# A change to a kernel

A Trainium2 kernel in raw Bass. Each change is traced through the code before it is run; then its result is given, and at the end why.

## The inputs

From the reference program:

~~~python
kernel_name = 'mk_decoder_preln_d2_seqx_r8_5553f2'
~~~

The reference program's inputs, by name, type and shape:

~~~text
x: float32 [16, 128, 128]
ctx_768: float32 [16, 128, 96]
L0_attn_w_qkv: float32 [128, 384]
L0_attn_w_out: float32 [128, 128]
L0_attn_b_out: float32 [128]
L0_xattn_Wq: float32 [128, 128]
L0_xattn_bq: float32 [128]
L0_xattn_Wk: float32 [96, 128]
L0_xattn_bk: float32 [128]
L0_xattn_Wv: float32 [96, 128]
L0_xattn_bv: float32 [128]
L0_xattn_Wo: float32 [128, 128]
L0_xattn_bo: float32 [128]
L0_ffn_Wg: float32 [128, 8]
L0_ffn_bg: float32 [8]
L0_ffn_W1: float32 [8, 128, 512]
L0_ffn_b1: float32 [8, 512]
L0_ffn_W2: float32 [8, 512, 128]
L0_ffn_b2: float32 [8, 128]
L1_attn_Wq: float32 [128, 1024]
L1_attn_Wkv: float32 [128, 2048]
L1_attn_Wo: float32 [1024, 128]
L1_xattn_Wv: float32 [64, 128]
L1_xattn_bv: float32 [64]
L1_xattn_Wt: float32 [64, 96]
L1_xattn_bt: float32 [64]
L1_ffn_w_gate: float32 [352, 128]
L1_ffn_w_up: float32 [352, 128]
L1_ffn_w_down: float32 [128, 352]
~~~

## The kernel

This version passes the check below. Parts that the changes do not touch are left out, as marked.

~~~python
from contextlib import ExitStack
import concourse.bass as bass
from concourse import mybir
F32 = mybir.dt.float32
F32R = mybir.dt.float32r
BF16 = mybir.dt.bfloat16
ALU = mybir.AluOpType
ACT = mybir.ActivationFunctionType
AX = mybir.AxisListType
B = 16
S = 128
D = 128
C = 96
E = 8
H = 16
HD = D // H
NG = 4
# ... lines 18 to 21 left out
def wait(eng, sem, t, per=1, plus=0):
    value = per * t + plus
    if isinstance(value, int) and value <= 0:
        return
    eng.wait_ge(sem, value)
# ... lines 27 to 35 left out
def valid(t, count):
    return not isinstance(t, int) or 0 <= t < count
def loop_staged(eng, count, step, ahead=2, behind=1):
# ... lines 39 to 54 left out
def give_back(nc, *stages):
    nc.all_engine_barrier()
    nc.clear_and_free_semaphores([x for s in stages for x in s.values()])
    nc.all_engine_barrier()
def load_block(nc, M, d):
    with ExitStack() as ctx:
        s = semaphores(nc, "load", "x consts cleared stats aggr mv")
        with nc.Block() as block:
            @block.sync
            def _(sp):
                for q in range(4):
                    sp.dma_start(M.x[:, 4 * q:4 * q + 4, :],
                                 d["x"][4 * q:4 * q + 4].rearrange("b p d -> p b d")).then_inc(s["x"], 16)
                sp.wait_ge(s["x"], 64)
            @block.scalar
            def _(act):
                act.dma_start(M.ident[:, :], d["ident"]).then_inc(s["consts"], 16)
                act.dma_start(M.signs[:, :], d["signs"]).then_inc(s["consts"], 16)
                act.wait_ge(s["consts"], 32)
            @block.gpsimd
            def _(pool):
                nc.gpsimd.memset(M.ones[:, :], 1.0).then_inc(s["cleared"], 1)
                nc.gpsimd.memset(M.head_ones[:, :], 0.0).then_inc(s["cleared"], 1)
                for p in range(2):
                    nc.gpsimd.memset(M.kxx[p][:, :, :, :].bitcast(F32), 0.0).then_inc(s["cleared"], 1)
                    nc.gpsimd.memset(M.qxx[p][:, :, :, :].bitcast(F32), 0.0).then_inc(s["cleared"], 1)
                    nc.gpsimd.memset(M.v_exp[p][:, :, :], 0.0).then_inc(s["cleared"], 1)
                pool.wait_ge(s["cleared"], 8)
                nc.gpsimd.memset(diagonal(M.head_ones[:, :].rearrange("p (g c) -> p g c", g=1)), 1.0).then_inc(s["cleared"], 1)
                pool.wait_ge(s["cleared"], 9)
            @block.vector
            def _(dve):
                dve.wait_ge(s["x"], 64)
                with dve.Fori(0, B) as t:
                    wait(dve, s["aggr"], t)
                    nc.vector.bn_stats(M.stats[:, :], M.x[:, t, :]).then_inc(s["stats"], 1)
                    wait(dve, s["stats"], t, plus=1)
                    rest(dve, M)
                    nc.vector.bn_aggr(M.mv1[:, :], M.stats[:, :]).then_inc(s["aggr"], 1)
                    wait(dve, s["aggr"], t, plus=1)
                    nc.vector.tensor_copy(M.mv[:, t, :], M.mv1[:, :]).then_inc(s["mv"], 1)
                dve.wait_ge(s["mv"], B)
def scales_block(nc, M, tag):
    with ExitStack() as ctx:
        s = semaphores(nc, tag, "var root done")
        with nc.Block() as block:
            @block.vector
            def _(dve):
                nc.vector.tensor_scalar(M.rstd[:, :, 0], M.mv[:, :, 1], EPS_LN, None, ALU.add).then_inc(s["var"], 1)
                dve.wait_ge(s["root"], 1)
                nc.vector.reciprocal(M.rstd[:, :, 0], M.root[:, :]).then_inc(s["done"], 1)
                dve.wait_ge(s["done"], 1)
            @block.scalar
            def _(act):
                act.wait_ge(s["var"], 1)
                nc.scalar.activation(M.root[:, :], M.rstd[:, :, 0], ACT.Sqrt).then_inc(s["root"], 1)
def layer0_attention(nc, M, d, tag, cross):
# ... lines 112 to 118 stand in the diff
        wk = sb("wk", [KC, NG, 128])
        wv = sb("wv", [KC, D])
        wo = sb("wo", [D, D])
        bo = sb("bo", [1, D])
        bq = sb("bq", [1, NG, 128])
        xn, xt = sb("xn", [S, D]), sb("xt", [D, S])
        cb, ct = sb("cb", [S, C]), sb("ct", [C + 1, S])
        q_hi, k_hi = sb("q_hi", [128, NG, S], F32R), sb("k_hi", [128, NG, S], F32R)
        qx = [sb(f"qx{p}", [128, NG, S], F32R) for p in range(2)]
        kx = [sb(f"kx{p}", [128, NG, S], F32R) for p in range(2)]
        row = [sb(f"row{p}", [128, H * S], F32R) for p in range(2)]
        side = sb("side", [128, S], F32R)
        sidef = sb("sidef", [128, S])
        upper = sb("upper", [128, NG * S], BF16)
# ... lines 133 to 135 left out
        mt = sb("mt", [H, S], F32R)
        mt_lo = sb("mt_lo", [H, S], F32R)
        lt, lt_hi, lt_lo = sb("lt", [H, S]), sb("lt_hi", [H, S], F32R), sb("lt_lo", [H, S], F32R)
        probs = [sb(f"probs{p}", [S, NG, NG * S]) for p in range(2)]
        rden, on = sb("rden", [128, S]), sb("on", [128, S])
        kxx, qxx, v_exp, ones, x, ident = M.kxx, M.qxx, M.v_exp, M.ones, M.x, M.ident
        floor = M.floor
# ... lines 143 to 148 stand in the diff
            def _(sp):
                sp.dma_start(wq[:, :, :], d[tag + "_wq"]).then_inc(s["weights"], 16)
                sp.dma_start(wk[:, :, :], d[tag + "_wk"]).then_inc(s["weights"], 16)
                sp.dma_start(wv[:, :], d[tag + "_wv"]).then_inc(s["weights"], 16)
                sp.dma_start(wo[:, :], d[tag + "_wo"]).then_inc(s["weights"], 16)
                sp.dma_start(bo[:, :], d[tag + "_bo"]).then_inc(s["weights"], 16)
                if cross:
                    sp.dma_start(bq[:, :, :], d[tag + "_bq"]).then_inc(s["weights"], 16)
                    sp.dma_start(sidef[:, :], d["two_rows"]).then_inc(s["weights"], 16)
                else:
                    sp.dma_start(sidef[:, :], d["causal_side"]).then_inc(s["weights"], 16)
                    sp.dma_start(upperf[:, :], d["causal_upper"]).then_inc(s["weights"], 16)
# ... lines 161 to 171 stand in the diff
                        r = slice(32 * j, 32 * j + 32)
                        sp.dma_start(kxx[p][r, :, j, :].bitcast(F32), kx[p][r, :, :].bitcast(F32)).then_inc(s["kxx"], 16)
                def spread_rows(t, p):
                    wait(sp, s["mt"], t, plus=1)
                    sp.dma_start(row[p][ROW:ROW + 1, :].bitcast(F32), mt[:, :].bitcast(F32)).then_inc(s["row"], 16)
                    if cross:
                        wait(sp, s["mt_lo"], t, plus=1)
                        sp.dma_start(row[p][1:2, :].bitcast(F32), mt_lo[:, :].bitcast(F32)).then_inc(s["row"], 16)
                        wait(sp, s["lt_lo"], t, plus=1)
                        sp.dma_start(floor[p][0:1, :].bitcast(F32), lt_hi[:, :].bitcast(F32)).then_inc(s["lrow"], 16)
                        sp.dma_start(floor[p][1:2, :].bitcast(F32), lt_lo[:, :].bitcast(F32)).then_inc(s["lrow"], 16)
                sp.wait_ge(s["masks"], MASKS)
                if cross:
                    load_context(0)
                def step(t, p):
# ... lines 187 to 203 stand in the diff
                        nc.tensor.transpose(misc[0:C, 0:S], cb[:, :], ident[:, :]).then_inc(s["ct_ps"], 1)
                def queries(t):
                    wait(pe, s["xt"], t, plus=1)
                    wait(pe, s["kx"], t)
                    for g in range(NG):
                        o = qk_bank[:, g * S:(g + 1) * S]
                        mm = nc.tensor.matmul(o, wq[:, g, :], xt[:, :], start=True, stop=not cross)
# ... lines 211 to 223 stand in the diff
                    mm.then_inc(s["k_ps"], 1)
                def maxima(t, p, g):
                    if g == 0:
                        wait(pe, s["kxx"], t, per=64, plus=64)
                    wait(pe, s["maxed"], t, per=NG, plus=g - 1)
                    o = smax_bank[g % 2]
                    mm = nc.tensor.matmul(o[:, :], qx[p][:, g, :], kxx[p][:, g, :, :], start=True, stop=cross)
                    if not cross:
# ... lines 232 to 241 stand in the diff
                        wait(pe, s["maxed"], t, per=NG, plus=NG)
                    nc.tensor.transpose(misc[0:H, 0:S], m[:, :], ident[:, :]).then_inc(s["mt_ps"], 1)
                def scores(t, p, g):
                    if g == 0:
                        wait(pe, s["qxx"], t, per=64, plus=64)
                        wait(pe, s["row"], t, per=32 if cross else 16, plus=32 if cross else 16)
                        if cross:
                            wait(pe, s["lrow"], t, per=32, plus=32)
                    wait(pe, s["probs"], t, per=NG, plus=g - 1)
                    o = st_bank[g % 2]
                    nc.tensor.matmul(o[:, :], kx[p][:, g, :], qxx[p][:, g, :, :], start=True, stop=False)
                    nc.tensor.matmul(o[:, :], side[:, :], row[p][:, g * 512:(g + 1) * 512],
                                     start=False, stop=True).then_inc(s["st_ps"], 1)
                    if cross:
# ... lines 256 to 309 stand in the diff
                        nc.scalar.activation(ct[0:C, :], misc[0:C, 0:S], ACT.Copy).then_inc(s["ct"], 1)
                def high_queries(t):
                    wait(act, s["q_ps"], t, plus=1)
                    wait(act, s["qx"], t)
                    nc.scalar.activation(q_hi[:, :, :], qk_bank[:, :], ACT.Copy).then_inc(s["q_hi"], 1)
                def high_keys(t):
                    wait(act, s["k_ps"], t, plus=1)
                    wait(act, s["kx"], t)
                    nc.scalar.activation(k_hi[:, :, :], qk_bank[:, :], ACT.Copy).then_inc(s["k_hi"], 1)
                def exps(t, p, g):
                    wait(act, s["pv"], t, plus=-1)
                    wait(act, s["st_ps"], t, per=NG, plus=g + 1)
                    nc.scalar.activation(probs[p][:, g, :], st_bank[g % 2][:, :], ACT.Exp, scale=SCALE0).then_inc(s["probs"], 1)
                def turn_maxima(t):
                    wait(act, s["mt_ps"], t, plus=1)
                    wait(act, s["row"], t, per=32 if cross else 16)
                    nc.scalar.activation(mt[:, :], misc[0:H, 0:S], ACT.Copy).then_inc(s["mt"], 1)
                    if cross:
                        wait(act, s["lt_lo"], t)
                        nc.scalar.activation(lt[:, :], misc[0:H, 0:S], ACT.Exp, bias=M.minus_clamp[0:H, :],
                                             scale=SCALE0).then_inc(s["lt"], 1)
                        wait(act, s["lt"], t, plus=1)
# ... lines 332 to 345 stand in the diff
                    if valid(t, B):
# ... lines 347 to 352 stand in the diff
                grouped = lambda b: b[:, :].rearrange("p (g s) -> p g s", g=NG)
                def normalise(t):
                    wait(dve, s["xt_ps"], t)
                    nc.vector.tensor_scalar(xn[:, :], x[:, t, :], M.mv[:, t, 0:1], M.rstd[:, t, :],
                                            ALU.subtract, ALU.mult).then_inc(s["xn"], 1)
# ... lines 358 to 374 stand in the diff
                    mx = m_raw if cross else m
                    if g == 0:
                        wait(dve, s["m_clip" if cross else "mt_ps"], t)
                    wait(dve, s["smax_ps"], t, per=NG, plus=g + 1)
                    nc.vector.tensor_reduce(mx[:, 4 * g:4 * g + 4], smax_bank[g % 2][:, :].rearrange("p (j k) -> p j k", j=4),
                                            AX.X, ALU.max, negate=True).then_inc(s["maxed"], 1)
                    if cross and g == NG - 1:
                        wait(dve, s["maxed"], t, per=NG, plus=NG)
                        wait(dve, s["mt_ps"], t)
                        nc.vector.tensor_scalar(m[:, :], m_raw[:, :], CLAMP / SCALE0, -CLAMP / SCALE0,
                                                ALU.min, ALU.max).then_inc(s["m_clip"], 1)
                def turn_maxima(t):
                    wait(dve, s["lt"], t, plus=1)
                    wait(dve, s["row"], t, per=32)
                    nc.vector.tensor_tensor(mt_lo[:, :], misc[0:H, 0:S], mt[:, :].bitcast(F32), ALU.subtract).then_inc(s["mt_lo"], 1)
                    wait(dve, s["lt_hi"], t, plus=1)
                    wait(dve, s["lrow"], t, per=32)
                    nc.vector.tensor_tensor(lt_lo[:, :], lt[:, :], lt_hi[:, :].bitcast(F32), ALU.subtract).then_inc(s["lt_lo"], 1)
                def clip(t, p, g):
                    wait(dve, s["probs"], t, per=NG, plus=g + 1)
                    wait(dve, s["l_ps"], t, per=NG, plus=g + 1)
                    nc.vector.scalar_tensor_tensor(probs[p][:, g, :], probs[p][:, g, :], 1.0, l_bank[:, :],
                                                   ALU.min, ALU.max).then_inc(s["clipped"], 1)
                def finish(t):
                    wait(dve, s["pv"], t, plus=1)
                    nc.vector.reciprocal(rden[:, :], pv_bank[:, S:2 * S]).then_inc(s["rden"], 1)
                    wait(dve, s["rden"], t, plus=1)
                    wait(dve, s["y_ps"], t)
                    nc.vector.tensor_tensor(on[:, :], pv_bank[:, 0:S], rden[:, :], ALU.mult).then_inc(s["o_norm"], 1)
                def residual(t):
                    wait(dve, s["y_ps"], t, plus=1)
                    nc.vector.tensor_tensor(x[:, t, :], x[:, t, :], misc[:, 0:D], ALU.add).then_inc(s["x_done"], 1)
                    wait(dve, s["x_done"], t, plus=1)
                    row_statistics(nc, M, dve, s, t)
# ... lines 409 to 411 left out
                for p in range(2):
                    if cross:
                        nc.vector.memset(row[p][:, :].bitcast(F32), 0.0).then_inc(s["masks"], 1)
                        nc.vector.memset(floor[p][:, :].bitcast(F32), 0.0).then_inc(s["masks"], 1)
                    else:
                        nc.vector.tensor_scalar(row[p][:, :].rearrange("p (h q) -> p h q", h=H),
                                                ident[:, :].rearrange("p (a q) -> p a q", a=1).broadcast_to([S, H, S]),
                                                -BIG, None, ALU.mult).then_inc(s["masks"], 1)
                if cross:
                    nc.vector.memset(ct[C:C + 1, :], 1.0).then_inc(s["masks"], 1)
                    nc.vector.memset(M.minus_clamp[:, :], -CLAMP).then_inc(s["masks"], 1)
                else:
                    nc.vector.tensor_scalar(upper[:, :].rearrange("p (j k) -> p j k", j=4),
                                            upperf[:, :].rearrange("p (a k) -> p a k", a=1).broadcast_to([S, 4, S]),
# ... lines 426 to 449 stand in the diff
                        expand_values(t + 2, p)
                    if valid(t + 3, B):
                        normalise(t + 3)
                loop_staged(dve, B, step)
                dve.wait_ge(s["mv"], B)
    M.mv, M.mv_next = M.mv_next, M.mv
    return s
# ... lines 457 to 459 left out
def gate_block(nc, M, d):
    with ExitStack() as ctx:
        sb = lambda n, shape, dt=F32: ctx.enter_context(nc.sbuf_tensor(f"gate_{n}", shape, dt))
        s = semaphores(nc, "gate", """load w2 xn xt_ps xt hi lo logit_ps logits step exps sel_ps selt b2_ps x_done
            w_hi w_lo""")
        wg, bg, b2, falling = sb("wg", [D, E]), sb("bg", [1, E]), sb("b2", [E, D]), sb("falling", [S, E])
        xn, xt = [sb(f"xn{j}", [S, D]) for j in range(4)], sb("xt", [D, 4 * S])
# ... lines 467 to 472 left out
        with nc.Block() as block:
            @block.sync
            def _(sp):
                for n, t in (("gate_wg", wg), ("gate_bg", bg), ("gate_b2", b2), ("falling", falling)):
                    sp.dma_start(t[:, :], d[n]).then_inc(s["load"], 16)
                sp.dma_start(M.w1[:, :, :], d["w1"]).then_inc(s["w2"], 16)
                sp.dma_start(M.w2[:, :, :, :], d["w2"]).then_inc(s["w2"], 16)
                sp.dma_start(M.b1[:, :, :], d["b1"]).then_inc(s["w2"], 16)
                sp.wait_ge(s["w2"], 48)
            @block.gpsimd
            def _(pool):
                pass
            @block.tensor
            def _(pe):
                pe.wait_ge(s["load"], 64)
                with pe.Fori(0, NB) as q:
                    wait(pe, s["hi"], q)
                    wait(pe, s["lo"], q)
                    for j in range(4):
                        wait(pe, s["xn"], q, per=4, plus=j + 1)
                        nc.tensor.transpose(turn[:, j * S:(j + 1) * S], xn[j][:, :], M.ident[:, :]).then_inc(s["xt_ps"], 1)
                    wait(pe, s["xt"], q, plus=1)
                    wait(pe, s["logits"], q)
                    for j in range(4):
                        o = logit_bank[:, j * E:(j + 1) * E]
                        nc.tensor.matmul(o, xt[:, j * S:(j + 1) * S], wg[:, :], start=True, stop=False)
                        mm = nc.tensor.matmul(o, M.ones[0:1, 0:S], bg[:, :], start=False, stop=True)
                    mm.then_inc(s["logit_ps"], 1)
                pe.wait_ge(s["step"], 19)
                with pe.Fori(0, NB) as q:
                    wait(pe, s["x_done"], q, per=4)
                    wait(pe, s["selt"], q)
                    for j in range(4):
                        wait(pe, s["xn"], q, per=4, plus=4 * NB + j + 1)
                        nc.tensor.transpose(selt_bank[0:E, j * S:(j + 1) * S], xn[j][:, 0:E], M.ident[:, :]).then_inc(s["sel_ps"], 1)
                    wait(pe, s["selt"], q, plus=1)
                    for j in range(4):
                        mm = nc.tensor.matmul(b2_bank[:, j * S:(j + 1) * S], selt[:, j * S:(j + 1) * S], b2[:, :], start=True, stop=True)
                    mm.then_inc(s["b2_ps"], 1)
            @block.scalar
            def _(act):
                with act.Fori(0, NB) as q:
                    wait(act, s["xt_ps"], q, per=4, plus=4)
                    wait(act, s["logit_ps"], q)
                    nc.scalar.activation(xt[:, :], turn[:, :], ACT.Copy).then_inc(s["xt"], 1)
                    nc.scalar.activation(M.xt_hi[:, q, :], turn[:, :], ACT.Copy).then_inc(s["hi"], 1)
# ... lines 519 to 521 left out
                nc.scalar.activation(M.w1_hi[:, :, :], M.w1[:, :, :], ACT.Copy).then_inc(s["w_hi"], 1)
                with act.Fori(0, NB) as q:
                    wait(act, s["sel_ps"], q, per=4, plus=4)
                    wait(act, s["b2_ps"], q)
                    nc.scalar.activation(selt[:, :], selt_bank[0:E, :], ACT.Copy).then_inc(s["selt"], 1)
            @block.vector
            def _(dve):
                with dve.Fori(0, NB) as q:
                    wait(dve, s["xt_ps"], q, per=4)
                    for j in range(4):
                        nc.vector.tensor_scalar(xn[j][:, :], M.x[:, 4 * q + j, :], M.mv[:, 4 * q + j, 0:1],
                                                M.rstd[:, 4 * q + j, :], ALU.subtract, ALU.mult).then_inc(s["xn"], 1)
# ... lines 534 to 574 left out
                dve.wait_ge(s["xt_ps"], 4 * NB)
                with dve.Fori(0, NB) as q:
                    for j in range(4):
                        wait(dve, s["sel_ps"], q, per=4, plus=0)
                        V.tensor_copy(xn[j][:, 0:E], M.sel[:, 4 * q + j, :]).then_inc(s["xn"], 1)
                    wait(dve, s["b2_ps"], q, plus=1)
                    for j in range(4):
                        V.tensor_tensor(M.x[:, 4 * q + j, :], M.x[:, 4 * q + j, :], b2_bank[:, j * S:(j + 1) * S], ALU.add).then_inc(s["x_done"], 1)
                dve.wait_ge(s["x_done"], B)
                dve.wait_ge(s["w_lo"], 1)
def expert_block(nc, M, d):
    with ExitStack() as ctx:
        sb = lambda n, shape, dt=F32: ctx.enter_context(nc.sbuf_tensor(f"experts_{n}", shape, dt))
        s = semaphores(nc, "experts", "up h down x_done stats aggr mv")
# ... lines 589 to 591 left out
        with nc.Block() as block:
            @block.tensor
            def _(pe):
                def up(q, e):
                    for c in range(4):
                        wait(pe, s["h"], q, per=4 * E, plus=4 * e + c - 3)
                        o, w = up_bank[c], slice(c * 128, (c + 1) * 128)
# ... lines 599 to 601 left out
                def down(q, e):
                    wait(pe, s["h"], q, per=4 * E, plus=4 * e + 4)
                    wait(pe, s["x_done"], q, per=4 * E, plus=4 * e - 4)
                    for j in range(4):
                        for c in range(4):
                            mm = nc.tensor.matmul(down_bank[e % 2][:, j * S:(j + 1) * S], h[e % 2][:, c, j * S:(j + 1) * S],
                                                  M.w2[:, e, c, :], start=(c == 0), stop=(c == 3))
                    mm.then_inc(s["down"], 1)
# ... lines 610 to 636 left out
            def _(dve):
                def take(q, e):
                    wait(dve, s["down"], q, per=E, plus=e + 1)
                    for j in range(4):
                        if e > 0:
                            wait(dve, s["x_done"], q, per=4 * E, plus=4 * e + j - 3)
# ... lines 643 to 652 left out
    M.mv, M.mv_next = M.mv_next, M.mv
def turn_block(nc, M, tag, write):
    with ExitStack() as ctx:
        s = semaphores(nc, tag, "xn xt_ps out")
        xn = [ctx.enter_context(nc.sbuf_tensor(f"{tag}_xn{p}", [S, D], F32)) for p in range(2)]
        with nc.Block() as block:
            @block.vector
            def _(dve):
                def pair(t0):
                    for p in range(2):
                        t = t0 + p
                        wait(dve, s["xt_ps"], t0, plus=p - 1)
                        nc.vector.tensor_scalar(xn[p][:, :], M.x[:, t, :], M.mv[:, t, 0:1], M.rstd[:, t, :],
                                                ALU.subtract, ALU.mult).then_inc(s["xn"], 1)
                pairs(dve, B, pair)
            @block.tensor
            def _(pe):
                def pair(t0):
                    for p in range(2):
                        wait(pe, s["xn"], t0, plus=p + 1)
                        wait(pe, s["out"], t0, plus=p - 1)
                        nc.tensor.transpose(M.bank[p][:, 0:S], xn[p][:, :], M.ident[:, :]).then_inc(s["xt_ps"], 1)
                pairs(pe, B, pair)
            @block.scalar
            def _(act):
                def pair(t0):
                    for p in range(2):
                        wait(act, s["xt_ps"], t0, plus=p + 1)
                        nc.scalar.activation(write(t0 + p), M.bank[p][:, 0:S], ACT.Copy).then_inc(s["out"], 1)
                pairs(act, B, pair)
def batch_attention(nc, M, d):
    with ExitStack() as ctx:
# ... lines 685 to 687 left out
        PAIR, HB = H // 2, 64
# ... lines 689 to 695 left out
        row = [sb(f"row{p}", [128, H * S], F32R) for p in range(2)]
# ... lines 697 to 699 left out
        m, mt = sb("m", [S, H]), sb("mt", [H, S], F32R)
        probs = sb("probs", [S, H, S])
        rden, on = sb("rden", [128, 4 * S]), sb("on", [128, PAIR, S])
        xt, yt = M.xt_all, M.yt_all
        smax_bank, st_bank, ring, o_bank, den_bank = M.bank[0:2], M.bank[2:4], (M.bank[4], M.bank[7]), M.bank[5], M.bank[6]
        G = 16
        with nc.Block() as block:
# ... lines 707 to 719 left out
            def _(pool):
                for p in range(2):
                    nc.gpsimd.memset(qe[p][:, :, :, :], 0.0).then_inc(s["masks"], 1)
                with pool.Fori(0, G) as t:
                    wait(pool, s["proj"], t, per=6)
                    nc.gpsimd.tensor_copy(xg[:, :], xt[:, bass.ds(8 * t, 8), :]).then_inc(s["xg"], 1)
            @block.tensor
            def _(pe):
                def project(t, p):
                    wait(pe, s["xg"], t, plus=1)
                    for half in range(2):
# ... lines 731 to 734 left out
                        for r in range(4):
                            mm = nc.tensor.matmul(ring[half][:, r * S:(r + 1) * S], wq[:, 4 * half + r, :], xg[:, :], start=True, stop=True)
                        mm.then_inc(s["proj"], 1)
                    for half in range(2):
                        wait(pe, s["qe"], t, per=4, plus=2 * half + 2)
                        for r in range(4):
                            mm = nc.tensor.matmul(ring[half][:, r * S:(r + 1) * S], wk[:, 4 * half + r, :], xg[:, :], start=True, stop=True)
# ... lines 742 to 746 left out
                def maxima(t, p):
                    wait(pe, s["qb"], t, plus=1)
                    wait(pe, s["kb"], t, plus=1)
                    for g in range(4):
                        wait(pe, s["red"], t, per=4, plus=g - 1)
                        for j in range(4):
                            h = 4 * g + j
                            mm = nc.tensor.matmul(smax_bank[g % 2][:, j * S:(j + 1) * S], qb[:, h // 2, h % 2, :], kb[:, h // 2, :],
                                                  start=True, stop=True)
                        mm.then_inc(s["smax_ps"], 1)
                def turn_maxima(t, p):
                    wait(pe, s["vt"], t, per=2, plus=2)
                    wait(pe, s["maxed"], t, plus=1)
                    nc.tensor.transpose(ring[0][0:H, 0:S], m[:, :], M.ident[:, :]).then_inc(s["mt_ps"], 1)
                def scores(t, p):
# ... lines 762 to 772 left out
                def values(t, p, half):
                    wait(pe, s["probs"], t, per=4, plus=2 * half + 2)
                    wait(pe, s["on"], t, per=2, plus=half)
                    for bank, weights in ((o_bank, vt[p]), (den_bank, None)):
                        for r in range(4):
                            for j in range(2):
                                h = 8 * half + 2 * r + j
                                w = M.ones[:, 0:HB] if weights is None else weights[:, h * HB:(h + 1) * HB]
                                mm = nc.tensor.matmul(bank[HB * j:HB * j + HB, r * S:(r + 1) * S], w, probs[:, h, :], start=True, stop=True)
                    mm.then_inc(s["pv"], 1)
                def result(t, p, more):
                    wait(pe, s["on"], t, per=2, plus=2)
                    if more:
                        wait(pe, s["vt"], t, per=2, plus=4)
                    for r in range(PAIR):
                        mm = nc.tensor.matmul(ring[1][:, 0:S], wo[:, r, :], on[:, r, :], start=(r == 0), stop=(r == PAIR - 1))
                    mm.then_inc(s["y_ps"], 1)
# ... lines 790 to 795 left out
                def step(t, p):
                    project(t + 1, 1 - p)
                    scores(t, p)
                    maxima(t + 1, 1 - p)
                    values(t, p, 0)
                    turn_maxima(t + 1, 1 - p)
                    values(t, p, 1)
                    result(t, p, True)
# ... lines 804 to 810 left out
            def _(act):
# ... lines 812 to 825 left out
                def turn_maxima(t, p):
                    wait(act, s["mt_ps"], t, plus=1)
                    wait(act, s["row"], t, per=16)
                    nc.scalar.activation(mt[:, :], ring[0][0:H, 0:S], ACT.Copy).then_inc(s["mt"], 1)
                def result(t, p):
                    wait(act, s["y_ps"], t, plus=1)
                    nc.scalar.activation(yt[:, bass.ds(8 * t, 8), :], ring[1][:, 0:S].rearrange("p (s i) -> p s i", i=B),
                                         ACT.Copy).then_inc(s["y"], 1)
# ... lines 834 to 837 left out
                def step(t, p):
                    queries(t + 1, 1 - p)
                    exps(t, p)
                    turn_maxima(t + 1, 1 - p)
                    result(t, p)
# ... lines 843 to 847 left out
            def _(dve):
# ... lines 849 to 862 left out
                def maxima(t, p):
# ... lines 864 to 874 left out
                    nc.vector.tensor_reduce(m[:, :], mx[:, :, :], AX.X, ALU.max, negate=True).then_inc(s["maxed"], 1)
# ... lines 876 to 892 left out
                def step(t, p):
                    operands(t + 1, 1 - p)
                    maxima(t + 1, 1 - p)
                    finish(t, p, 0)
                    finish(t, p, 1)
# ... lines 898 to 901 left out
def back_block(nc, M, tag):
    with ExitStack() as ctx:
        s = semaphores(nc, tag, "y_ps x_done stats aggr mv part")
        part = [ctx.enter_context(nc.sbuf_tensor(f"{tag}_part{p}", [D, S], F32)) for p in range(2)]
        with nc.Block() as block:
            @block.scalar
            def _(act):
                def pair(t0):
                    for p in range(2):
                        wait(act, s["y_ps"], t0, plus=p - 1)
                        nc.scalar.activation(part[p][:, :], M.yt_all[:, :, t0 + p], ACT.Copy).then_inc(s["part"], 1)
                pairs(act, B, pair)
            @block.tensor
            def _(pe):
                def pair(t0):
                    for p in range(2):
                        wait(pe, s["part"], t0, plus=p + 1)
                        wait(pe, s["x_done"], t0, plus=p - 1)
                        nc.tensor.transpose(M.bank[p][:, 0:D], part[p][:, :], M.ident[:, :]).then_inc(s["y_ps"], 1)
                pairs(pe, B, pair)
            @block.vector
            def _(dve):
                def pair(t0):
                    for p in range(2):
                        t = t0 + p
                        wait(dve, s["y_ps"], t0, plus=p + 1)
                        nc.vector.tensor_tensor(M.x[:, t, :], M.x[:, t, :], M.bank[p][:, 0:D], ALU.add).then_inc(s["x_done"], 1)
                        wait(dve, s["x_done"], t0, plus=p + 1)
                        row_statistics(nc, M, dve, s, t)
                pairs(dve, B, pair)
                dve.wait_ge(s["mv"], B)
    M.mv, M.mv_next = M.mv_next, M.mv
# ... lines 934 to 940 left out
    nc.vector.tensor_copy(M.mv_next[:, t, :], M.mv1[:, :]).then_inc(s["mv"], 1)
    wait(dve, s["mv"], t, plus=1)
def cosine_block(nc, M, d):
    with ExitStack() as ctx:
# ... lines 945 to 950 left out
        xn, xt, cb, ct = sb("xn", [S, D]), sb("xt", [D, S]), sb("cb", [S, C]), sb("ct", [C, S])
# ... lines 952 to 958 left out
            def _(sp):
                for n, t in (("cos_wv", wv), ("cos_wt", wt), ("cos_bias", bias)):
                    sp.dma_start(t[:, :], d[n]).then_inc(s["load"], 16)
                def context(t, p):
                    wait(sp, s["ct_ps"], t, plus=-1)
                    sp.dma_start(cb[p][:, :], d["ctx"][t, :, :]).then_inc((s["cload0"], s["cload1"])[p], 16)
                loop(sp, lambda: context(0, 0), lambda t, p: context(t + 1, 1 - p), lambda t, p: None)
# ... lines 966 to 970 left out
                    nc.tensor.transpose(x_bank[:, 0:S], xn[p][:, :], M.ident[:, :]).then_inc(s["xt_ps"], 1)
# ... lines 972 to 991 left out
                def step(t, p):
                    front(t + 1, 1 - p)
                    back(t, p)
# ... lines 995 to 1015 left out
                def step(t, p):
                    front(t + 1, 1 - p)
                    back(t, p)
# ... lines 1019 to 1034 left out
                    nc.vector.tensor_tensor(M.x[:, t, :], M.x[:, t, :], cosine[p][:, :], ALU.add).then_inc(s["x_done"], 1)
                    wait(dve, s["x_done"], t, plus=1)
                    row_statistics(nc, M, dve, s, t)
                def step(t, p):
                    front(t + 1, 1 - p)
                    back(t, p)
# ... lines 1041 to 1044 left out
    M.mv, M.mv_next = M.mv_next, M.mv
# ... lines 1046 to 1060 left out
I = 352
IC = (128, 128, 96)
def fp4_rows_block(nc, M, d):
    with ExitStack() as ctx:
# ... lines 1065 to 1067 left out
        xn, a, sign, tmp = (sb(n, [S, B * D]) for n in ("xn", "a", "sign", "tmp"))
# ... lines 1069 to 1073 left out
        with nc.Block() as block:
            @block.sync
            def _(sp):
                sp.dma_start(w[:, :, :], d["mlp_w"]).then_inc(s["load"], 16)
                sp.dma_start(wd[:, :], d["mlp_wd"]).then_inc(s["load"], 16)
# ... lines 1079 to 1115 left out
            def _(pe):
                pe.wait_ge(s["step"], 20)
                for n in range(2):
                    at = 0
                    for c, rows in enumerate(IC):
                        k = (3 * n + c) * D
                        mm = nc.tensor.transpose(M.bank[n][:, at:at + rows], wq[0:rows, k:k + D], M.ident[0:rows, 0:rows])
# ... lines 1123 to 1125 left out
                for c, rows in enumerate(IC):
                    if rows < 128:
                        nc.tensor.transpose(M.bank[2][:, c * D:(c + 1) * D], dq[:, 0:128], M.ident[:, :])
                    mm = nc.tensor.transpose(M.bank[2][0:rows, c * D:(c + 1) * D], dq[:, at:at + rows], M.ident[:, :])
                    at += rows
                mm.then_inc(s["turned"], 1)
def mlp_block(nc, M, d, out):
    with ExitStack() as ctx:
        sb = lambda n, shape, dt=F32: [ctx.enter_context(nc.sbuf_tensor(f"mlp_{n}{p}", shape, dt)) for p in range(2)]
        s = semaphores(nc, "mlp", """xcopy xt_ps xt gate_ps up_ps silu h parts step ht_ps ht y_ps x_done out""")
        xs, xt, g, h, a, sign = sb("xs", [S, D]), sb("xt", [D, S]), sb("g", [S, I]), sb("h", [S, I]), sb("a", [S, I]), sb("sign", [S, I])
# ... lines 1137 to 1141 left out
        with nc.Block() as block:
            @block.gpsimd
            def _(pool):
                def copy(t, p):
                    wait(pool, s["xt_ps"], t, plus=-1)
                    nc.gpsimd.tensor_copy(xs[p][:, :], M.xq[:, t, :]).then_inc(s["xcopy"], 1)
                loop_pairs(pool, B, lambda: copy(0, 0), lambda t, p: copy(t + 1, 1 - p), lambda t, p: None)
            @block.tensor
            def _(pe):
# ... lines 1151 to 1153 left out
                    nc.tensor.transpose(x_bank[:, 0:S], xs[p][:, :], M.ident[:, :]).then_inc(s["xt_ps"], 1)
# ... lines 1155 to 1158 left out
                def back(t, p):
# ... lines 1160 to 1162 left out
                    for c, rows in enumerate(IC):
                        mm = nc.tensor.transpose(ht_bank[0:rows, c * S:(c + 1) * S], hq[p][:, at:at + rows], M.ident[:, :])
# ... lines 1165 to 1168 left out
                    for c, rows in enumerate(IC):
                        mm = nc.tensor.matmul(y_bank[:, 0:D], ht[p][0:rows, c, :], M.down_w[0:rows, c, :], start=(c == 0), stop=(c == 2))
                    mm.then_inc(s["y_ps"], 1)
                def step(t, p):
                    front(t + 1, 1 - p)
                    back(t, p)
# ... lines 1175 to 1197 left out
                def step(t, p):
                    front(t + 1, 1 - p)
                    middle(t + 1, 1 - p)
                    back(t, p)
# ... lines 1202 to 1220 left out
                    nc.vector.tensor_tensor(M.x[:, t, :], M.x[:, t, :], y_bank[:, 0:D], ALU.add).then_inc(s["x_done"], 1)
                def step(t, p):
                    gate(t + 1, 1 - p)
                    quantise(t, p)
                    back(t, p)
# ... lines 1226 to 1230 left out
            def _(sp):
                for q in range(4):
                    sp.wait_ge(s["x_done"], 4 * q + 4)
                    sp.dma_start(out[4 * q:4 * q + 4].rearrange("b p d -> p b d"),
                                 M.x[:, 4 * q:4 * q + 4, :]).then_inc(s["out"], 16)
                sp.wait_ge(s["out"], 64)
# ... lines 1237 to 1241 left out
            def _(sp):
                for q in range(4):
                    sp.dma_start(out[4 * q:4 * q + 4].rearrange("b p d -> p b d"),
                                 M.x[:, 4 * q:4 * q + 4, :]).then_inc(s["out"], 16)
                sp.wait_ge(s["out"], 64)
class Memory:
    pass
def build(nc, d, out, stop=99):
    M = Memory()
    with ExitStack() as ctx:
        sb = lambda n, shape, dt=F32: ctx.enter_context(nc.sbuf_tensor(n, shape, dt))
        M.bank = [ctx.enter_context(nc.psum_tensor(f"bank{i}", [128, 512], F32)) for i in range(8)]
        M.x = sb("x", [S, B, D])
        M.scrap = sb("scrap", [1, 1])
        M.stats, M.mv1 = sb("stats", [S, 6]), sb("mv1", [S, 2])
        M.mv, M.mv_next = sb("mv_a", [S, B, 2]), sb("mv_b", [S, B, 2])
        M.root, M.rstd = sb("root", [S, B]), sb("rstd", [S, B, 1])
        M.ident = sb("ident", [128, 128])
        M.signs = sb("signs", [128, 2])
        M.ones = sb("ones", [128, 128])
        M.head_ones = sb("head_ones", [128, 128])
# ... lines 1263 to 1318 left out
def layout(i):
    import numpy as np
    row = np.arange(128)
# ... lines 1322 to 1345 left out
    HB = 64
# ... lines 1347 to 1363 left out
~~~

## The check

Each version is built for the chip and then run in the instruction-level simulator with its race detector on. The run must end, and the outputs must be finite and agree with the reference within bounds. A version can fail by a data race, a semaphore race, a deadlock, NaN or inf, wrong values, a read of memory that it has not written, or a refusal by the build. The simulator fills memory that was never written with NaN and refuses most reads of bytes that still belong to an earlier tile. The race detector takes semaphore waits and drains, with what follows from them, as order. Queue order serves between TensorE's matmuls and transposes, except in the row-tile case below; on another engine it does not order a compute instruction's write after an earlier compute instruction's read, whatever the distance. It also counts as data races, when nothing orders them, two engines on one PSUM bank and 32-partition quadrant, reads included; two matmuls from different row tiles of one tiling mode into one bank and quadrant; and two Pool instructions in which different Q7 cores both read or both write the same 16 partitions, the cores being counted from each operand's start partition. A wait on an engine's compute instruction covers its earlier compute instructions. Most reads of SBUF or PSUM bytes last written under another tensor's name are refused, padding included.

## Change 1, to the kernel above

~~~diff
--- before.py
+++ after.py
@@ -112,7 +112,7 @@
     with ExitStack() as ctx:
         sb = lambda n, shape, dt=F32: ctx.enter_context(nc.sbuf_tensor(f"{tag}_{n}", shape, dt))
         s = semaphores(nc, tag, """weights masks xn xt_ps xt q_ps q_hi qx qxx k_ps k_hi kx kxx v_ps v_exp
-            smax_ps maxed m_clip mt_ps mt mt_hi mt_lo row st_ps probs pv rden o_norm y_ps x_done stats aggr mv
+            smax_ps maxed m_clip mt_ps mt mt_hi mt_lo row st_ps probs weighted pv rden o_norm y_ps x_done stats aggr mv
             cload ct_ps ct lt_hi lt_lo lt lrow l_ps clipped""")
         KC = C + 1 if cross else D
         wq = sb("wq", [D, NG, 128])
@@ -143,6 +143,8 @@
         MASKS = 7 if cross else 5
         smax_bank, st_bank, qk_bank, pv_bank, l_bank, misc = (
             M.bank[0:2], M.bank[2:4], M.bank[4], M.bank[5], M.bank[6], M.bank[7])
+        xt_bank = misc if cross else l_bank
+        kv = ct if cross else xt
         ROW = 0 if cross else S - 1
         with nc.Block() as block:
             @block.sync
@@ -161,11 +163,6 @@
                 def load_context(t):
                     wait(sp, s["ct_ps"], t)
                     sp.dma_start(cb[:, :], d["ctx"][t, :, :]).then_inc(s["cload"], 16)
-                def spread_queries(t, p):
-                    wait(sp, s["qx"], t, plus=1)
-                    for j in range(4):
-                        r = slice(32 * j, 32 * j + 32)
-                        sp.dma_start(qxx[p][r, :, j, :].bitcast(F32), qx[p][r, :, :].bitcast(F32)).then_inc(s["qxx"], 16)
                 def spread_keys(t, p):
                     wait(sp, s["kx"], t, plus=1)
                     for j in range(4):
@@ -187,17 +184,27 @@
                     if valid(t + 1, B):
                         spread_rows(t + 1, 1 - p)
                     if valid(t + 2, B):
-                        spread_queries(t + 2, p)
                         spread_keys(t + 2, p)
                     if cross and valid(t + 3, B):
                         load_context(t + 3)
                 loop_staged(sp, B, step)
+            @block.gpsimd
+            def _(pool):
+                def spread_queries(t, p):
+                    wait(pool, s["qx"], t, plus=1)
+                    for j in range(4):
+                        r = slice(32 * j, 32 * j + 32)
+                        pool.dma_start(qxx[p][r, :, j, :].bitcast(F32), qx[p][r, :, :].bitcast(F32)).then_inc(s["qxx"], 16)
+                def step(t, p):
+                    if valid(t + 2, B):
+                        spread_queries(t + 2, p)
+                loop_staged(pool, B, step)
             @block.tensor
             def _(pe):
                 def turn_x(t):
                     wait(pe, s["xn"], t, plus=1)
-                    wait(pe, s["x_done"], t, plus=-2)
-                    nc.tensor.transpose(misc[:, 0:S], xn[:, :], ident[:, :]).then_inc(s["xt_ps"], 1)
+                    wait(pe, s["v_exp"], t)
+                    nc.tensor.transpose(xt_bank[:, 0:S], xn[:, :], ident[:, :]).then_inc(s["xt_ps"], 1)
                     if cross:
                         wait(pe, s["cload"], t, per=16, plus=16)
                         wait(pe, s["xt"], t, plus=1)
@@ -211,13 +218,13 @@
                         if cross:
                             mm = nc.tensor.matmul(o, bq[:, g, :], ones[0:1, 0:S], start=False, stop=True)
                     mm.then_inc(s["q_ps"], 1)
-                def keys_values(t):
-                    if cross:
-                        wait(pe, s["ct"], t, plus=1)
-                    kv = ct if cross else xt
+                def project_values(t):
                     if valid(t - 1, B):
                         wait(pe, s["lt_lo" if cross else "mt"], t)
                     nc.tensor.matmul(misc[:, 0:D], kv[:, :], wv[:, :], start=True, stop=True).then_inc(s["v_ps"], 1)
+                def keys(t):
+                    if cross:
+                        wait(pe, s["ct"], t, plus=1)
                     wait(pe, s["qx"], t, plus=1)
                     for g in range(NG):
                         mm = nc.tensor.matmul(qk_bank[:, g * S:(g + 1) * S], wk[:, g, :], kv[:, :], start=True, stop=True)
@@ -232,10 +239,7 @@
                         mm = nc.tensor.matmul(o[:, :], identb[:, :], upper[:, :], start=False, stop=True)
                     mm.then_inc(s["smax_ps"], 1)
                 def turn_maxima(t):
-                    if valid(t + 1, B):
-                        wait(pe, s["ct" if cross else "xt"], t, plus=2)
-                    else:
-                        wait(pe, s["x_done"], t, plus=-1)
+                    wait(pe, s["x_done"], t, plus=-1)
                     if cross:
                         wait(pe, s["m_clip"], t, plus=1)
                     else:
@@ -256,54 +260,65 @@
                         wait(pe, s["clipped"], t, per=NG, plus=g)
                         nc.tensor.matmul(l_bank[:, :], side[:, :], floor[p][:, g * 512:(g + 1) * 512],
                                          start=True, stop=True).then_inc(s["l_ps"], 1)
-                def values(t, p):
-                    wait(pe, s["v_exp"], t, plus=1)
-                    wait(pe, s["clipped" if cross else "probs"], t, per=NG, plus=NG)
-                    wait(pe, s["o_norm"], t)
-                    for part in range(2):
-                        for j in range(4):
-                            for g in range(NG):
-                                w = v_exp[p][:, 4 * g + j, :] if part == 0 else M.head_ones[:, 32 * j:32 * j + 32]
-                                mm = nc.tensor.matmul(pv_bank[32 * g:32 * g + 32, part * S:(part + 1) * S], w,
-                                                      probs[p][:, g, j * S:(j + 1) * S], start=(j == 0), stop=(j == 3))
-                    mm.then_inc(s["pv"], 1)
+                def values(t, p, part):
+                    if part == 0:
+                        wait(pe, s["v_exp"], t, plus=1)
+                        wait(pe, s["clipped" if cross else "probs"], t, per=NG, plus=NG)
+                        wait(pe, s["o_norm"], t)
+                    for j in range(4):
+                        for g in range(NG):
+                            w = v_exp[p][:, 4 * g + j, :] if part == 0 else M.head_ones[:, 32 * j:32 * j + 32]
+                            mm = nc.tensor.matmul(pv_bank[32 * g:32 * g + 32, part * S:(part + 1) * S], w,
+                                                  probs[p][:, g, j * S:(j + 1) * S], start=(j == 0), stop=(j == 3))
+                    mm.then_inc(s["pv" if part else "weighted"], 1)
                 def result(t):
                     wait(pe, s["o_norm"], t, plus=1)
-                    if valid(t + 2, B):
-                        wait(pe, s["v_exp"], t, plus=3)
+                    if valid(t + 3, B):
+                        wait(pe, s["ct" if cross else "xt"], t, plus=4)
+                    else:
+                        wait(pe, s["v_exp"], B)
+                        wait(pe, s["lt_lo" if cross else "mt"], min(t + 2, B))
                     nc.tensor.matmul(misc[:, 0:D], on[:, :], wo[:, :], start=True, stop=False)
                     nc.tensor.matmul(misc[:, 0:D], ones[0:1, 0:S], bo[:, :], start=False, stop=True).then_inc(s["y_ps"], 1)
                 pe.wait_ge(s["weights"], 16 * 7)
                 pe.wait_ge(s["masks"], MASKS)
                 def step(t, p):
-                    for g in range(NG):
-                        if valid(t + 1, B):
-                            maxima(t + 1, 1 - p, g)
-                        if g == 1 and valid(t - 1, B):
-                            result(t - 1)
-                        if g >= 2 and valid(t, B):
-                            scores(t, p, g - 2)
                     if valid(t + 2, B):
                         turn_x(t + 2)
-                    if valid(t + 1, B):
-                        turn_maxima(t + 1)
+                    if valid(t, B):
+                        scores(t, p, 0)
+                        scores(t, p, 1)
+                    if valid(t - 1, B):
+                        result(t - 1)
                     if valid(t, B):
                         scores(t, p, 2)
                     if valid(t + 2, B):
                         queries(t + 2)
                     if valid(t, B):
                         scores(t, p, 3)
+                    if valid(t + 1, B):
+                        maxima(t + 1, 1 - p, 0)
+                        maxima(t + 1, 1 - p, 1)
                     if valid(t + 2, B):
-                        keys_values(t + 2)
+                        keys(t + 2)
+                    if valid(t + 1, B):
+                        maxima(t + 1, 1 - p, 2)
+                        maxima(t + 1, 1 - p, 3)
                     if valid(t, B):
-                        values(t, p)
+                        values(t, p, 0)
+                    if valid(t + 1, B):
+                        turn_maxima(t + 1)
+                    if valid(t, B):
+                        values(t, p, 1)
+                    if valid(t + 2, B):
+                        project_values(t + 2)
                 loop_staged(pe, B, step)
             @block.scalar
             def _(act):
                 def turn_x(t):
                     wait(act, s["xt_ps"], t, plus=1)
                     wait(act, s["q_ps" if cross else "k_ps"], t)
-                    nc.scalar.activation(xt[:, :], misc[:, 0:S], ACT.Copy).then_inc(s["xt"], 1)
+                    nc.scalar.activation(xt[:, :], xt_bank[:, 0:S], ACT.Copy).then_inc(s["xt"], 1)
                     if cross:
                         wait(act, s["ct_ps"], t, plus=1)
                         wait(act, s["k_ps"], t)
@@ -332,14 +347,11 @@
                         wait(act, s["lrow"], t, per=32)
                         nc.scalar.activation(lt_hi[:, :], lt[:, :], ACT.Copy).then_inc(s["lt_hi"], 1)
                 def step(t, p):
+                    if valid(t + 2, B):
+                        turn_x(t + 2)
                     if valid(t, B):
                         exps(t, p, 0)
                         exps(t, p, 1)
-                    if valid(t + 2, B):
-                        turn_x(t + 2)
-                    if valid(t + 1, B):
-                        turn_maxima(t + 1)
-                    if valid(t, B):
                         exps(t, p, 2)
                     if valid(t + 2, B):
                         high_queries(t + 2)
@@ -347,6 +359,8 @@
                         exps(t, p, 3)
                     if valid(t + 2, B):
                         high_keys(t + 2)
+                    if valid(t + 1, B):
+                        turn_maxima(t + 1)
                 loop_staged(act, B, step)
             @block.vector
             def _(dve):
@@ -358,17 +372,17 @@
                 def stack_queries(t, p):
                     wait(dve, s["q_hi"], t, plus=1)
                     wait(dve, s["st_ps"], t, per=NG, plus=-NG)
-                    wait(dve, s["qxx"], t, per=64, plus=-64)
+                    wait(dve, s["qxx"], t, per=64)
                     nc.vector.scalar_tensor_tensor(qx[p][:, :, :], q_hi[:, :, :].bitcast(F32), M.signs[:, 0:1], grouped(qk_bank),
                                                    ALU.mult, ALU.add).then_inc(s["qx"], 1)
                 def stack_keys(t, p):
                     wait(dve, s["k_hi"], t, plus=1)
-                    wait(dve, s["kxx"], t, per=64, plus=-64)
+                    wait(dve, s["kxx"], t, per=64)
                     nc.vector.scalar_tensor_tensor(kx[p][:, :, :], k_hi[:, :, :].bitcast(F32), M.signs[:, 1:2], grouped(qk_bank),
                                                    ALU.mult, ALU.add).then_inc(s["kx"], 1)
                 def expand_values(t, p):
                     wait(dve, s["v_ps"], t, plus=1)
-                    wait(dve, s["pv"], t, plus=-1)
+                    wait(dve, s["weighted"], t, plus=-1)
                     o = diagonal(v_exp[p][:, :, :].rearrange("p (g j) c -> p g (j c)", j=4))
                     nc.vector.tensor_copy(o, misc[:, 0:D].rearrange("p (g j c) -> p g j c", g=4, j=4)).then_inc(s["v_exp"], 1)
                 def maxima(t, g):
@@ -426,24 +440,24 @@
                                             -BIG, None, ALU.mult).then_inc(s["masks"], 1)
                     nc.vector.tensor_copy(identb[:, :], ident[:, :]).then_inc(s["masks"], 1)
                 def step(t, p):
-                    for g in range(NG):
-                        if valid(t + 1, B):
-                            maxima(t + 1, g)
-                        if g == 1 and valid(t - 1, B):
-                            residual(t - 1)
                     if cross and valid(t, B):
                         clip(t, p, 0)
                         clip(t, p, 1)
-                    if cross and valid(t + 1, B):
-                        turn_maxima(t + 1)
+                    if valid(t - 1, B):
+                        residual(t - 1)
                     if cross and valid(t, B):
                         clip(t, p, 2)
                     if valid(t + 2, B):
                         stack_queries(t + 2, p)
                     if cross and valid(t, B):
                         clip(t, p, 3)
+                    if valid(t + 1, B):
+                        for g in range(NG):
+                            maxima(t + 1, g)
                     if valid(t + 2, B):
                         stack_keys(t + 2, p)
+                    if cross and valid(t + 1, B):
+                        turn_maxima(t + 1)
                     if valid(t, B):
                         finish(t)
                     if valid(t + 2, B):
~~~

### Trace

1. Inventory of the diff.
- Semaphore list: adds `weighted`.
- `xt_bank` is `misc` (bank 7) when cross, else `l_bank` (bank 6). `kv` is hoisted.
- `spread_queries` moves from SP to a new Pool stream. It copies `qx` to `qxx` and increments `qxx`.
- PE `turn_x` waits on `v_exp` instead of `x_done`. `keys_values` is split into `keys` and `project_values`.
- PE `turn_maxima` always waits `x_done` plus -1. `values` is split by part, with `weighted` and `pv`. `result` has new waits. The PE step is reordered.
- ACT: `turn_x` comes first, `turn_maxima` last.
- DVE: `qxx` and `kxx` waits become `64*t`, `expand_values` waits on `weighted`, and the step is reordered.

2. Bank 7, cross, middle step t. The PE writes it in this order: `turn_x(t+2)` (x, then context), `result(t-1)`, `turn_maxima(t+1)`, `project_values(t+2)`.
- `turn_x(t+2)` waits `v_exp` >= t+2, so `expand_values(t+1)` has read the previous projection.
- The context transpose waits `xt` >= t+3, so ACT has read the x transpose.
- `result(t-1)` waits `wait(pe, s["ct" ...], t, plus=4)` with argument t-1, that is `ct` >= t+3. The context copy is out.
- `turn_maxima(t+1)` waits `x_done` >= t, which is `residual(t-1)`.
- `project_values(t+2)` waits `lt_lo` >= t+2. `lt_lo` follows `mt_lo` on DVE and `lt`, `lt_hi` on ACT, so every reader is past.
The cycle is closed in the steady state.

3. Bank 7 at the ends.
- t=-2: `turn_x(0)`, then `keys(0)` waits `ct` >= 1, then `project_values(0)` with no maxima before it.
- t=-1: `turn_x(1)` waits `v_exp` >= 1 and `keys(1)` waits `ct` >= 2 before `turn_maxima(0)`.
- t=14: `result(13)` takes the else arm, with `v_exp` >= 16 and `lt_lo` >= min(15,16)=15, both produced in step 13.
- t=15: `lt_lo` >= 16.
- t=16: `result(15)` must follow the read in `residual(14)`, and no `turn_maxima` stands between. It waits `o_norm` >= 16. `finish(15)` comes after `residual(14)` on DVE, and a wait on an instruction covers earlier ones.

4. Non-cross: is bank 6 or `xt` overwritten early? Bank 6 has no other user here, since the `l_bank` matmul and `clip` run only when cross. `project_values(t+1)` now reads `xt` after `keys(t+1)`, while ACT `turn_x(t+2)` waits only `k_ps` >= t+2. It also waits `xt_ps` >= t+3, and that transpose follows the PE wait `v_exp` >= t+2, hence after the `v_ps` matmul. The same chain protects `ct` through `ct_ps`. `result(t-1)` waits `xt` >= t+3, which is harmless. In bank 7, `project_values(t+2)` waits `mt` >= t+2, the ACT read.

5. Pool DMA into `qxx[p]`, index t+2. Is the read by `scores(t)` finished? Pool waits `qx` >= t+3. `stack_queries(t+2)` waits `st_ps` >= 4(t+2)-4 = 4t+4, all four scores. Its overwrite of `qx[p]` needs `maxima(t)` done, and DVE waited that `smax_ps` in step t-1. The source `qx[p]` from index t was drained, since `qxx` >= 64(t+2) covers index t+1. Both operands are SBUF and fp32 on each side, so no cast arises, and 32×4 runs per DMA are few. Zeros outside the diagonal come from `load_block`.

6. Can mixed increments meet a `qxx` or `kxx` wait? The Trainium skill's DMA page warns that two DMAs in flight on one semaphore can fill the count. PE waits 64t+64 for index t. Index t+1 DMAs start only after `qx(t+1)`, which waits 64(t+1), so all of index t has landed. `kxx` is the same through `kx`. Since every count is complete before the next group starts, SP and Pool completion orders do not matter.

7. `kx[p]`, `kxx[p]`. `stack_keys(t+2)` overwrites `kx[p]` read by `scores(t)`. DVE already waited `st_ps` >= 4t+4 in `stack_queries(t+2)`. `kxx[p]` was read by `maxima(t)`, one step before.
`qk_bank`: `queries(t+2)` waits `kx` >= t+2, and `keys(t+2)` waits `qx` >= t+3. The maxima between them use banks 0 and 1.

8. `values` split. Part 0 waits `o_norm` >= t. Part 1 writes columns S to 2S after part 0's groups are complete, so a start flag clearing bits there loses nothing. The skill says only bits are cleared, not data. `finish(t)` waits `pv` >= t+1, incremented by part 1. `expand_values(t+2)` overwrites `v_exp[p]` after `weighted` >= t+1, which is `values(t, p, 0)`, the only part reading it. `exps` still waits `pv` for `probs`.

9. Rows. `row[1-p]` for t+1 is written after `mt` >= t+2. The transpose behind it follows `scores(t-1)` on PE, the last reader. `floor` is the same. ACT overwrites `mt` after `row` >= 32(t+1), which includes the DMA of `mt_lo(t)` and so DVE's read of `mt`.

10. Deadlock, cross, step t.
- PE `turn_x(t+2)` needs `xn` t+3, `v_exp` t+2 and `cload`, all ends of step t-1. ACT `turn_x` is first.
- Scores 0 and 1 need `row` and `lrow` of t, from step t-1, plus clip 0. DVE is on clips 0 and 1.
- `result(t-1)` needs `o_norm` t, made in step t-1. DVE `residual(t-1)` follows.
- Score 2, clip 2; `queries`, ACT `high_queries`. `stack_queries` needs `st_ps` 4t+4. PE's score 3 needs `probs` 4t+2 only, and its floor matmul needs `clipped` 4t+3, clip 2, which is earlier on DVE. No cycle.
- Maxima 0 and 1 issue, `keys` needs `qx`, already stacked. Maximum 2 needs `maxed` 4(t+1)+1. DVE reads them in turn, then `stack_keys` after ACT `high_keys`.
- `values` part 0 needs four clips. `turn_maxima(t+1)` needs `m_clip`, before `stack_keys` on DVE. ACT `turn_maxima`, DVE `turn_maxima`, then `finish` needs `pv`, whose part 1 precedes `project_values`. Then `expand_values` and `normalise(t+3)` with `xt_ps` t+3.
- SP: `spread_rows(t+1)` then `spread_keys(t+2)`. `stack_keys(t+2)` needs only `kxx` of t+1, from SP's step t-1.
- Pool: `stack_queries(t+2)` needs Pool's index t+1.

11. Startup. t=-2: `stack_queries(0)` and `stack_keys(0)` wait for 0 and pass. `normalise(1)` waits `xt_ps` >= 1. `normalise(0)` and the bounds of `loop_staged` are in lines left out, but they are not altered, and the new `valid(t + 3, B)` in `result` amounts to t+2, already used in the step. `min(t + 2, B)` is reached only with an integer t.

12. Same-engine overwrites on DVE. `rden` is rewritten after `pv` >= t+1, whose part 0 waited `o_norm` >= t. `on` waits `y_ps` >= t. `m_raw` waits `m_clip`. `xn` waits `xt_ps`. The closing `mv` wait of each statistics call still orders `mv1`.

13. Weighing. No fault is found. The riskiest new access is the delayed `project_values` read of `xt` or `ct` against ACT's next copy, closed by `wait(pe, s["v_exp"], t)` ahead of the next transpose. Next is Pool's DMA into `qxx`, closed by the `st_ps` wait in `stack_queries`. The residual risk lies in the unseen loop helper. The forecast is a pass.

Verdict before the run: it passes the check (chance of passing: 88 in 100).

### Result

The version passed the check.

## Why change 1 passed

A near version failed with a semaphore race:

~~~text
SemaphoreRace: PE (I-305) waits for semaphore $117 self_qxx >= 64, which can be met by Pool (I-215) (incremented it to 16), Pool (I-216) (incremented it to 32), Pool (I-217) (incremented it to 48), Pool (I-218) (incremented it to 64) and also by Pool (I-220) (incremented it to 80), Pool (I-221) (incremented it to 96), Pool (I-222) (incremented it to 112), Pool (I-223) (incremented it to 128): on hardware the wait may pass after either.
~~~

From that version to this one:

~~~diff
--- before.py
+++ after.py
@@ -278,5 +278,5 @@
                     else:
                         wait(pe, s["v_exp"], B)
-                        wait(pe, s["lt_lo" if cross else "mt"], t, plus=2)
+                        wait(pe, s["lt_lo" if cross else "mt"], min(t + 2, B))
                     nc.tensor.matmul(misc[:, 0:D], on[:, :], wo[:, :], start=True, stop=False)
                     nc.tensor.matmul(misc[:, 0:D], ones[0:1, 0:S], bo[:, :], start=False, stop=True).then_inc(s["y_ps"], 1)
@@ -373,10 +373,10 @@
                     wait(dve, s["q_hi"], t, plus=1)
                     wait(dve, s["st_ps"], t, per=NG, plus=-NG)
-                    wait(dve, s["qxx"], t, per=64, plus=-64)
+                    wait(dve, s["qxx"], t, per=64)
                     nc.vector.scalar_tensor_tensor(qx[p][:, :, :], q_hi[:, :, :].bitcast(F32), M.signs[:, 0:1], grouped(qk_bank),
                                                    ALU.mult, ALU.add).then_inc(s["qx"], 1)
                 def stack_keys(t, p):
                     wait(dve, s["k_hi"], t, plus=1)
-                    wait(dve, s["kxx"], t, per=64, plus=-64)
+                    wait(dve, s["kxx"], t, per=64)
                     nc.vector.scalar_tensor_tensor(kx[p][:, :, :], k_hi[:, :, :].bitcast(F32), M.signs[:, 1:2], grouped(qk_bank),
                                                    ALU.mult, ALU.add).then_inc(s["kx"], 1)
~~~

The weakest point is `qxx`: eight Pool DMAs for two indices can share one count. The rule, in the skill's DMA page and the message, is that two in-flight DMAs on one semaphore can fill each other's count.

In the near version `wait(dve, s["qxx"], t, per=64, plus=-64)` asks nothing at index 1, since 64-64=0. So `qx` for index 1 could be produced while index 0's four DMAs were in flight. Pool could then issue the second four, and PE's wait for 64, likely `scores(0)`, could be met by either group. That is the message: 16 to 64 from one group, 80 to 128 from the next.

Now `wait(dve, s["qxx"], t, per=64)` makes index 1 wait for 64, so all of index 0 has landed before `qx` lets Pool go on.

The first kernel had the same `plus=-64`. There SP issued `spread_queries` before `spread_keys`, and PE passed the `kxx` wait in `maxima(t+1)` before `queries(t+2)`. The checker's covering rule likely carried that to `qxx`. The change moves the copies to Pool and places `queries(t+2)` before the maxima, removing that cover.

The `kxx` line is tightened too, but DVE already reads all of `maxima(t+1)` before `stack_keys(t+2)`, so it was covered. That variant alone was not run. The `min(t + 2, B)` line mends a separate fault that the message does not report: with `plus=2`, `result(15)` would wait for 17 on a semaphore that gets only 16 increments, a deadlock at the end.

On a chip. No chip run of this version is shown, and a pass in the simulator leaves that open.

The trace in hindsight. The forecast was right. Step 6 decided it: it asked whether mixed increments can meet a `qxx` wait, and closed it because index t+1 waits 64(t+1) before `qx`. The near run confirms that this wait is what holds. Step 11 rested on the left-out `loop_staged` lines for its bounds; the pass settles that doubt for the simulator. Step 13 ranked the late `project_values` read above the shared `qxx` count, and for `qxx` named only the `st_ps` wait, though step 6 had the line that mattered.

To carry over. When DMAs that share one semaphore across loop trips move to another queue, or the consumer's order changes, check that each trip's first DMA is ordered after the full count of the trip before, or after every wait for that count, since double-buffered data does not make the count safe.
